# A change to a kernel

A Trainium2 kernel in raw Bass. Each change is traced through the code before it is run; then its result is given, and at the end why.

## The kernel

This version passes the check below. Parts that the changes do not touch are left out, as marked.

~~~python
from contextlib import ExitStack
import concourse.bass as bass
from concourse import mybir
F32 = mybir.dt.float32
BF16 = mybir.dt.bfloat16
I32 = mybir.dt.int32
U32 = mybir.dt.uint32
ALU = mybir.AluOpType
ACT = mybir.ActivationFunctionType
AX = mybir.AxisListType.X
P = 128
BANK = 512
RSQRT_SEED = 0x5F3759DF
NEWTON = 3
RSQRT_OPS = 3 + 3 * NEWTON
def attention_moe_kernel(nc, x, ctx, Wq, bq, Wk, bk, Wv, bv, Wo, bo, gamma, beta,
                         Wg, W1, W2, W3, Ws1, Ws2, Ws3, out):
    B, S, D = x.shape
    SK = ctx.shape[1]
    HD = Wq.shape[1]
    DH = 64
    NH = HD // DH
    E, _, H = W1.shape
    HS = Ws1.shape[1]
    TOPK = 4
    EPS_LN, EPS_ATT = 1e-5, 1e-3
    T = B * S
    KC = D // P
    HP = HD // P
    HK = NH * SK
    CK = (HK + P - 1) // P
    HKP = CK * P
    BK = B * SK
    HB = BANK // SK
    SB = -(-NH // HB)
    TG = 4
    GT = TG * P
    NT = T // P
    NG = NT // TG
    CAP = 4 * T * TOPK // E
    REG = CAP + P
    DUMMY = E * REG
    TRASH = DUMMY + P
    ROW = D + 2 * E
    Y_AT, W_AT = D, D + E
    NX = 8
    BLOCKS = -(-((T * TOPK + E * (P - 1)) // P) // NX) * NX
    LAG = 3
    TURNS = BLOCKS // NX
    YPAIRS = TOPK * T
    YROWS = YPAIRS + 2 * E * P
    EW = 3 * D
    EARLY = 5
    MID = NG // 2
    RING = 4
# ... lines 56 to 58 left out
    lists = nc.dram_tensor("expert_lists", [TRASH + P, ROW], F32, kind="Internal").ap()
    xn2T_d = nc.dram_tensor("xn2T_d", [NG, P, KC * GT], F32, kind="Internal").ap()
    x2_d = nc.dram_tensor("x2_d", [T, D], F32, kind="Internal").ap()
    y_d = nc.dram_tensor("y_d", [YROWS, D], F32, kind="Internal").ap()
    with ExitStack() as stack:
        def sb(name, shape, dt=F32, scope=stack):
            return scope.enter_context(nc.sbuf_tensor(name, shape, dt))
        def sem(name):
            return stack.enter_context(nc.semaphore(name))
# ... lines 68 to 70 left out
        AVO = KC * HK + CK * D
        avo = big[:, a_at:a_at + B * AVO].rearrange("p (b n) -> p b n", b=B)
        A = avo[:, :, 0:KC * HK].rearrange("p b (k n) -> p k b n", k=KC)
        VO = avo[:, :, KC * HK:AVO].rearrange("p b (c n) -> p b c n", c=CK)
        MIDDLE = (a_at + (B - 1) * AVO) // EW
# ... lines 76 to 79 left out
        before = sb("before", [P, P], BF16)
# ... lines 81 to 99 left out
        before_sum = sb("before_sum", [P, 2, E], BF16)
# ... lines 101 to 106 left out
        NB = 3 * HP + KC
# ... lines 108 to 163 left out
        prob = sb("prob", [P, TG, E], scope=p1)
# ... lines 165 to 169 left out
        gsum = sb("gsum", [P, E], scope=p1)
# ... lines 171 to 197 left out
        psum = stack.enter_context(nc.psum_tensor("psum", [P, 8 * BANK], F32))
        def bank(i, n=1):
            return psum[:, i * BANK:(i + n) * BANK]
# ... lines 201 to 230 left out
        def wait(eng, name, n):
            if not isinstance(n, int) or n > 0:
                eng.wait_ge(s[name] if isinstance(name, str) else name, n)
        def counter(eng, name, first, by):
            due = eng.alloc_register(f"due_{name}")
            eng.reg_mov(due, first)
            def wait_due(n):
                if isinstance(n, int):
                    wait(eng, name, n)
                else:
                    eng.wait_ge(s[name], due)
                    eng.reg_add(due, due, by)
            return wait_due
        def ago(j, p, d):
            return j + (p - d) // 2, (p - d) % 2
        def live(j, p):
            return not isinstance(j, int) or 0 <= 2 * j + p < NG
        def tile_ago(j, p, t, d):
            return (*ago(j, p, -((t - d) // TG)), (t - d) % TG)
        def num(j, p, t=None):
            return j * 2 + p if t is None else j * (2 * TG) + (p * TG + t)
        def wrap(n, size):
            return n % size
        def phase1(eng, step):
            for g in range(2):
                for t in range(TG):
                    step(0, g, t)
            with eng.Fori(1, NG // 2) as j:
                for p in range(2):
                    for t in range(TG):
                        step(j, p, t)
        def drain(step, first, last):
            for n in range(first, last + 1):
                step(NG // 2, n // TG, n % TG)
        def turns(eng, stages, order, load_turn=None):
            def turn(i, qs, skip):
                of_turn = load_turn(i) if load_turn else None
                for q in qs:
                    for lag in order:
                        if not skip(q, lag):
                            stages[lag](i + (q - lag) // NX, (q - lag) % NX, of_turn and of_turn(q, lag))
            turn(0, range(NX), lambda q, lag: q < lag)
            with eng.Fori(1, TURNS) as i:
                turn(i, range(NX), lambda q, lag: False)
            turn(TURNS, range(LAG), lambda q, lag: q >= lag)
        def table(eng, name, row, n, max_val):
            regs = [eng.alloc_register(f"{name}{k}") for k in range(n)]
            def load_turn(i):
                eng.reg_load(regs, tab[row:row + 1, bass.ds(i * NX, n)])
                values = [eng.snap(r, min_val=0, max_val=max_val) for r in regs]
                return lambda q, lag: values[q - lag + LAG] if q - lag + LAG < n else None
# ... lines 282 to 302 left out
        def p0_bank(q):
            return bank(number[q] % 8)
        def phase0_over(eng):
            eng.wait_ge(s["ln1_ready"], 1)
            eng.wait_ge(s["p0_act"], len(moved_by["act"]))
            eng.wait_ge(s["p0_dve"], len(moved_by["dve"]))
# ... lines 309 to 355 left out
            def step(j, p, t):
                jn, pn = ago(j, p, -1)
                if live(j, p):
                    wait(sp, "xn_ready", num(j, p, t) + 1)
                    load_x(jn, pn, t)
                if live(j, p):
                    sp.dma_start(y_d[bass.ds(num(j, p, t) * GT, GT), :].rearrange("(p r) d -> p r d", p=P),
                                 zero[:, :].unsqueeze(1).to_broadcast([P, TG, D])).then_inc(s["zeroed"], 16)
                if t == 2 and live(j, p):
                    wait(sp, "x2_ready", num(*ago(j, p, 1)) * TG)
                    sp.dma_start(xres[:, p, :, :], xt[bass.ds(num(j, p) * GT, GT), :]
                                 .rearrange("(t p) d -> p t d", p=P)).then_inc(ld_xres[p], 16)
                if t == 3 and live(*ago(j, p, 1)):
                    jh, ph = ago(j, p, 1)
                    wait(sp, "x2_ready", (num(jh, ph) + 1) * TG)
                    sp.dma_start(x2_d[bass.ds(num(jh, ph) * GT, GT), :].rearrange("(t p) d -> p t d", p=P),
                                 x2[:, ph, :, :]).then_inc(x2_stored[ph], 16)
                if t == 1 and live(*ago(j, p, 2)):
                    jh, ph = ago(j, p, 2)
                    wait(sp, "xn2T_sbuf", (num(jh, ph) + 1) * 2)
                    sp.dma_start(xn2T_d[bass.ds(num(jh, ph), 1), :, :].rearrange("o p n -> (o p) n"),
                                 xn2T[:, :, :].rearrange("p k n -> p (k n)")).then_inc(s["xn2T_stored"], 16)
# ... lines 378 to 435 left out
            def load_turn(i, of_turn):
                for q in range(NX):
                    wait(sp, "xbT_psum", (i - 1) * NX + (q + 1))
                    wait(sp, "yrow_ready", (i - 1) * NX + (q + 1))
                    wait(sp, "eh_ready", (i - 1) * NX + (q + 1))
                    sp.dma_start(xblk[:, q, :], lists[bass.ds(of_turn(q, 0), P), :]).then_inc(ld_x[q], 16)
# ... lines 442 to 478 left out
        def _(pool):
# ... lines 480 to 508 left out
            pool.affine_select(out=upto[:, :, :], in_=upto[:, :, :], compare_op=ALU.is_ge, fill=0.0, base=0,
                               pattern=[[1, E], [-1, E]], channel_multiplier=0).then_inc(s["upto_ready"], 1)
            pool.wait_ge(s["ld_bc"], 32)
            slots_due = counter(pool, "slot_ready", 1, 1)
            def step(j, p, t):
                if live(j, p):
                    wait(pool, "inverted", num(j, p, t) + 1)
                    e3 = sm[:, t % 2, 0:HK].rearrange("p (h k) -> p h k", h=NH)
                    pool.tensor_tensor(e3, e3, sinv[:, t % 2, :].unsqueeze(2).to_broadcast([P, NH, SK]), ALU.mult
                                       ).then_inc(s["probs_ready"], 1)
                if t == 0 and live(*ago(j, p, 1)):
                    jh, ph = ago(j, p, 1)
                    wait(pool, ld_xres[ph], (jh + 1) * 16)
                    pool.tensor_tensor(xres[:, ph, :, :], xres[:, ph, :, :],
                                       beta_b[:, :].unsqueeze(1).to_broadcast([P, TG, D]), ALU.add
                                       ).then_inc(s["xb_ready"], 1)
                if t >= 2 and live(*ago(j, p, 2)):
                    jh, ph = ago(j, p, 2)
                    if t == 2:
                        wait(pool, "rows_ready", (num(jh, ph) + 1) * TG)
                        wait(pool, "rows_of_y_ready", num(jh, ph) + 1)
                        wait(pool, "weights_ready", num(jh, ph) + 1)
                        slots_due(num(jh, ph) + 1)
                    for tt in ((0, 1) if t == 2 else (2, 3)):
                        for k in range(TOPK):
                            pool.indirect_dma_start(
                                out=lists, out_offset=bass.IndirectOffsetOnAxis(ap=slot[:, ph, tt, k:k + 1], axis=0),
                                in_=rows[:, ph, tt, :], in_offset=None).then_inc(lists_ready[ph], 16)
            phase1(pool, step)
            drain(step, 0, 2 * TG - 1)
            pool.wait_ge(s["zeroed"], 16 * NT)
            outputs_due = counter(pool, "eo_ready", NX + 1, 1)
            def scatter_block(i, q):
                wait(pool, "yrow_ready", i * NX + (q + 1))
                outputs_due(i * NX + (q + 1))
                pool.indirect_dma_start(
                    out=y_d, out_offset=bass.IndirectOffsetOnAxis(ap=yrow[:, q:q + 1], axis=0),
                    in_=eo[:, q, :], in_offset=None).then_inc(scattered[q], 16)
# ... lines 547 to 551 left out
        def p0_copy(eng, dst, src, bias=None):
# ... lines 553 to 585 left out
        def _(act):
# ... lines 587 to 593 left out
            def norm_x(j, p, t):
                wait(act, "ln1g_ready", num(j, p) + 1)
                wait(act, "res_ready", num(j, p, t) + (1 - TG))
                wait(act, ld_xin[t], (num(j, p) + 1) * 16)
                nc.scalar.activation(xn[:, t, :], xin[:, t, :], ACT.Identity, scale=ln1g[:, p, t, 0:1],
                                     bias=ln1g[:, p, t, 1:2]).then_inc(s["xn_ready"], 1)
            def move_xnT(j, p, t):
                wait(act, "scores_psum", (num(j, p, t) - 1) * SB)
                wait(act, "xt_psum", num(j, p, t) + 1)
                nc.scalar.activation(xnT[:, t % 2, :, :].rearrange("p k n -> p (k n)"), pt_ps[:, HKP:HKP + D], ACT.Copy
                                     ).then_inc(s["xnT_sbuf"], 1)
            def move_xn2T(jh, ph, half):
                g = num(jh, ph)
                wait(act, "xn2T_stored", g * 16)
                wait(act, "xn2T_psum", g * 2 + (half + 1))
                nc.scalar.activation(xn2T[:, :, half * 2 * P:(half + 1) * 2 * P],
                                     m_ps.rearrange("p (k n) -> p k n", k=KC), ACT.Copy).then_inc(s["xn2T_sbuf"], 1)
# ... lines 611 to 615 left out
            def step(j, p, t):
                jh, ph = ago(j, p, 1)
                j2, p2 = ago(j, p, 2)
                if t == 1 and live(j2, p2):
                    wait(act, "slot_e_ready", num(j2, p2))
                    wait(act, "prefix_psum", num(j2, p2) + 1)
                    nc.scalar.activation(pos[:, :, :].rearrange("p t e -> p (t e)"), m_ps[:, 0:TG * E], ACT.Copy
                                         ).then_inc(s["pos_sbuf"], 1)
                if t == 3 and live(jh, ph):
                    move_xn2T(jh, ph, 0)
                jn, pn, tn = tile_ago(j, p, t, -1)
                if live(j, p) and live(jn, pn):
                    move_xnT(jn, pn, tn)
                if t == 0 and live(j2, p2):
                    wait(act, "lshifted", num(j2, p2) + 1)
                    nc.scalar.activation(lexp[:, :, :], lexp[:, :, :], ACT.Exp).then_inc(s["lexped"], 1)
                if live(j, p):
                    n = num(j, p, t)
                    wait(act, "inverted", n - 1)
                    wait(act, "pt_psum", (n - 1) * 3)
                    for h in range(NH):
                        if h % HB == 0:
                            wait(act, "nmax_ready", n * 2 + (1 if h < 2 * HB else 2))
                        last = nc.scalar.activation(sm[:, t % 2, h * SK:(h + 1) * SK], head_scores(h, h + 1), ACT.Exp,
                                                    bias=nmax[:, t % 2, h:h + 1], accum_out=ssum[:, t % 2, h:h + 1])
                        if h % HB == HB - 1 or h == NH - 1:
                            last.then_inc(s["exped"], 1)
                if t == 3 and live(jh, ph):
                    move_xn2T(jh, ph, 1)
                jm, pm, tm = tile_ago(j, p, t, 1)
                if live(jm, pm):
                    m = num(jm, pm, tm)
                    for c in range(0, CK, 4):
                        wait(act, "out_psum", m - 1)
                        wait(act, "pt_psum", m * 3 + (c // 4 + 1))
                        k = min(4, CK - c)
                        nc.scalar.activation(pT[:, tm % 2, c:c + k, :].rearrange("p c n -> p (c n)"),
                                             pt_ps[:, c * P:(c + k) * P], ACT.Copy).then_inc(s["pT_sbuf"], 1)
                jx, px, tx = tile_ago(j, p, t, -2)
                if live(jx, px):
                    norm_x(jx, px, tx)
                if t == 3 and live(jh, ph):
                    wait(act, "lshifted", num(jh, ph))
                    wait(act, "logits_psum", num(jh, ph) + 1)
                    nc.scalar.activation(logits[:, :, :].rearrange("p t e -> p (t e)"), m_ps[:, 0:TG * E], ACT.Copy
                                         ).then_inc(s["logits_sbuf"], 1)
                if t == 2 and live(jh, ph):
                    for tt in range(TG):
                        wait(act, lists_ready[ph], jh * (16 * TG * TOPK))
                        wait(act, "nmr3_ready", num(jh, ph) + 1)
                        nc.scalar.activation(rows[:, ph, tt, 0:D], x2[:, ph, tt, :], ACT.Identity,
                                             scale=nw3[:, 2, tt:tt + 1], bias=nmr3[:, tt:tt + 1]
                                             ).then_inc(s["rows_ready"], 1)
            phase1(act, step)
            drain(step, 0, 1)
            def shared_silu(g, c):
                wait(act, "s_gated", (g - 1) * 2 + (c + 1))
                wait(act, "s_psum", g * 2 + (c + 1))
                nc.scalar.activation((sg if g < MID else sg_end)[:, c, :], bank(c), ACT.Silu).then_inc(s["s_silu"], 1)
            act.wait_ge(s["pt_psum"], NT * 3)
            shared_silu(0, 0)
            shared_silu(0, 1)
            drain(step, 2, TG)
            shared_silu(1, 0)
            drain(step, TG + 1, 2 * TG - 1)
            shared_silu(1, 1)
            for g in range(2, MID):
                for c in range(KC):
# ... lines 684 to 698 left out
        def rsqrt(dve, name, base, var, eps, w):
            def after(i):
                dve.wait_ge(s[name], base + i)
            nc.vector.tensor_scalar(w[:, 0, :], var, eps, None, ALU.add).then_inc(s[name], 1)
            after(1)
            nc.vector.tensor_scalar(w[:, 1, :].bitcast(I32), w[:, 0, :].bitcast(I32), 1, None, ALU.logical_shift_right
                                    ).then_inc(s[name], 1)
            after(2)
            nc.vector.tensor_scalar(w[:, 2, :].bitcast(I32), w[:, 1, :].bitcast(I32), -1.0, float(RSQRT_SEED),
                                    ALU.mult, ALU.add).then_inc(s[name], 1)
            for k in range(NEWTON):
                after(3 + 3 * k)
                nc.vector.tensor_tensor(w[:, 3, :], w[:, 2, :], w[:, 2, :], ALU.mult).then_inc(s[name], 1)
                after(4 + 3 * k)
                nc.vector.scalar_tensor_tensor(w[:, 1, :], w[:, 3, :], -0.5, w[:, 0, :], ALU.mult, ALU.mult
                                               ).then_inc(s[name], 1)
                after(5 + 3 * k)
                nc.vector.scalar_tensor_tensor(w[:, 2, :], w[:, 1, :], 1.5, w[:, 2, :], ALU.add, ALU.mult
                                               ).then_inc(s[name], 1)
        @block.vector
        def _(dve):
# ... lines 720 to 765 left out
            def group_ln1(j, p):
                wait(dve, "xn_ready", (num(j, p) - 1) * TG)
                nc.vector.tensor_scalar(ln1g[:, p, :, :], ln1[:, bass.ds(wrap(num(j, p), NG) * TG, TG), :], 1.0, None, ALU.mult
                                        ).then_inc(s["ln1g_ready"], 1)
            dve.wait_ge(s["ln1_ready"], 1)
            group_ln1(0, 0)
            phase0_over(dve)
            nc.vector.memset(sm[:, :, HK:HKP], 0.0).then_inc(s["pad_ready"], 1)
            res_stats_due = counter(dve, "res_stats", 2 * TG, TG)
            x2_stats_due = counter(dve, "x2_stats", 2 * TG, TG)
            probs_due = counter(dve, "prob_ready", 1, 1)
            tops_due = counter(dve, "top_ready", TG, TG)
            def second_norm(jh, ph):
                g = num(jh, ph)
                res_stats_due((g + 1) * TG)
                for t in range(TG):
                    nc.vector.bn_aggr(mv2[:, t, :], st2[:, t, :]).then_inc(s["mv2_ready"], 1)
                for t in range(TG):
                    wait(dve, "mv2_ready", g * TG + (t + 1))
                    wait(dve, "x2_ready", (g - 1) * TG + (t + 1))
                    nc.vector.scalar_tensor_tensor(scaled[:, t, :], res[:, t, :], mv2[:, t, 0:1], gamma_b[:, :],
                                                   ALU.subtract, ALU.mult).then_inc(s["scaled_ready"], 1)
                rsqrt(dve, "ln2_step", g * RSQRT_OPS, mv2[:, :, 1], EPS_ATT, nw2)
            def third_norm(jh, ph):
                g = num(jh, ph)
                wait(dve, "xb_ready", g + 1)
                wait(dve, "ln2_step", (g + 1) * RSQRT_OPS)
                for t in range(TG):
                    wait(dve, "scaled_ready", g * TG + (t + 1))
                    wait(dve, x2_stored[ph], jh * 16)
                    wait(dve, "rows_ready", (g - 1) * TG)
                    nc.vector.scalar_tensor_tensor(x2[:, ph, t, :], scaled[:, t, :], nw2[:, 2, t:t + 1],
                                                   xres[:, ph, t, :], ALU.mult, ALU.add).then_inc(s["x2_ready"], 1)
                for t in range(TG):
                    wait(dve, "x2_ready", g * TG + (t + 1))
                    nc.vector.bn_stats(st3[:, t, :], x2[:, ph, t, :]).then_inc(s["x2_stats"], 1)
                x2_stats_due((g + 1) * TG)
                for t in range(TG):
                    nc.vector.bn_aggr(mv3[:, t, :], st3[:, t, :]).then_inc(s["mv3_ready"], 1)
                wait(dve, "rows_ready", g * TG)
                wait(dve, "mv3_ready", (g + 1) * TG)
                rsqrt(dve, "ln3_step", g * RSQRT_OPS, mv3[:, :, 1], EPS_LN, nw3)
                wait(dve, "ln3_step", (g + 1) * RSQRT_OPS)
                nc.vector.scalar_tensor_tensor(nmr3[:, :], mv3[:, :, 0], -1.0, nw3[:, 2, :], ALU.mult, ALU.mult
                                               ).then_inc(s["nmr3_ready"], 1)
            def over_e(a):
                return a.unsqueeze(2).to_broadcast([P, TG, E])
            def shift_logits(jh, ph):
                g = num(jh, ph)
                wait(dve, "logits_sbuf", g + 1)
                nc.vector.tensor_reduce(lmax[:, :], logits[:, :, :], AX, ALU.max).then_inc(s["lmax_ready"], 1)
                wait(dve, "lmax_ready", g + 1)
                nc.vector.tensor_tensor(lexp[:, :, :], logits[:, :, :], over_e(lmax[:, :]), ALU.subtract
                                        ).then_inc(s["lshifted"], 1)
            def choose(jh, ph):
                g = num(jh, ph)
                wait(dve, "lexped", g + 1)
                nc.vector.tensor_reduce(lsum[:, :], lexp[:, :, :], AX, ALU.add).then_inc(s["lsum_ready"], 1)
                wait(dve, "lsum_ready", g + 1)
                nc.vector.reciprocal(linv[:, :], lsum[:, :]).then_inc(s["linv_ready"], 1)
                wait(dve, "linv_ready", g + 1)
                nc.vector.tensor_tensor(prob[:, :, :], lexp[:, :, :], over_e(linv[:, :]), ALU.mult
                                        ).then_inc(s["prob_ready"], 1)
                probs_due(g + 1)
                for t in range(TG):
                    nc.vector.max(top[:, t, :], prob[:, t, :]).then_inc(s["top_ready"], 1)
                tops_due((g + 1) * TG)
                for t in range(TG):
                    nc.vector.max_index(topi[:, t, :], top[:, t, :], prob[:, t, :]).then_inc(s["topi_ready"], 1)
                wait(dve, "topi_ready", (g + 1) * TG)
                nc.vector.tensor_copy(topf[:, :, :], topi[:, :, 0:TOPK]).then_inc(s["topf_ready"], 1)
                wait(dve, "topf_ready", g + 1)
                nc.vector.tensor_tensor(onehot[:, :, :, :].rearrange("p t k e -> p (t k) e"),
                                        iota_e[:, :].unsqueeze(1).to_broadcast([P, TG * TOPK, E]),
                                        topf[:, :, :].rearrange("p t k -> p (t k)").unsqueeze(2)
                                        .to_broadcast([P, TG * TOPK, E]), ALU.is_equal).then_inc(s["onehot_ready"], 1)
                wait(dve, "onehot_ready", g + 1)
                with nc.allow_low_precision(reason="sums of at most one 1"):
                    nc.vector.tensor_reduce(mask[:, :, :], onehot[:, :, :, :].rearrange("p t k e -> p t e k"), AX,
                                            ALU.add).then_inc(s["mask_ready"], 1)
                wait(dve, "mask_ready", g + 1)
                nc.vector.tensor_reduce(gsum[:, :], mask[:, :, :].rearrange("p t e -> p e t"), AX, ALU.add
                                        ).then_inc(s["gsum_ready"], 1)
                wait(dve, "pair_ready", g)
                nc.vector.tensor_tensor(pairs_e[:, :, :, :].rearrange("p t k e -> p (t k) e"),
                                        onehot[:, :, :, :].rearrange("p t k e -> p (t k) e"),
                                        pair[:, :, :].rearrange("p t k -> p (t k)").unsqueeze(2)
                                        .to_broadcast([P, TG * TOPK, E]), ALU.mult).then_inc(s["pairs_e_ready"], 1)
                wait(dve, "prefix_psum", g)
                wait(dve, "gsum_ready", g + 1)
                nc.vector.tensor_tensor(before_sum[:, 1 - ph, :], before_sum[:, ph, :], gsum[:, :], ALU.add
                                        ).then_inc(s["earlier_ready"], 1)
                wait(dve, "pairs_e_ready", g + 1)
                nc.vector.tensor_scalar(pair[:, :, :], pair[:, :, :], float(GT), None, ALU.add).then_inc(s["pair_ready"], 1)
                wait(dve, lists_ready[ph], jh * (16 * TG * TOPK))
                with nc.allow_low_precision(reason="whole numbers, sums of one of them and zeros"):
                    nc.vector.tensor_reduce(rows[:, ph, :, Y_AT:W_AT].bitcast(I32),
                                            pairs_e[:, :, :, :].rearrange("p t k e -> p t e k"), AX, ALU.add
                                            ).then_inc(s["rows_of_y_ready"], 1)
                nc.vector.tensor_tensor(rows[:, ph, :, W_AT:ROW], prob[:, :, :], mask[:, :, :], ALU.mult
                                        ).then_inc(s["weights_ready"], 1)
            def place(jh, ph):
                g = num(jh, ph)
                wait(dve, "pos_sbuf", g + 1)
                nc.vector.tensor_scalar(valid[:, :, :], pos[:, :, :], float(CAP), None, ALU.is_lt
                                        ).then_inc(s["valid_ready"], 1)
                nc.vector.tensor_tensor(base_e[:, :, :], pos[:, :, :],
                                        region[:, :].unsqueeze(1).to_broadcast([P, TG, E]), ALU.add
                                        ).then_inc(s["base_ready"], 1)
                wait(dve, "base_ready", g + 1)
                nc.vector.tensor_tensor(slot_e[:, :, :], base_e[:, :, :], valid[:, :, :], ALU.mult
                                        ).then_inc(s["slot_e_ready"], 1)
                wait(dve, "slot_e_ready", g + 1)
                nc.vector.tensor_tensor(picked[:, :, :, :], onehot[:, :, :, :],
                                        slot_e[:, :, :].unsqueeze(2).to_broadcast([P, TG, TOPK, E]), ALU.mult
                                        ).then_inc(s["picked_ready"], 1)
                wait(dve, "picked_ready", g + 1)
                nc.vector.tensor_reduce(slotf[:, :, :], picked[:, :, :, :], AX, ALU.add).then_inc(s["slotf_ready"], 1)
                wait(dve, "slotf_ready", g + 1)
                nc.vector.tensor_scalar(slot[:, ph, :, :], slotf[:, :, :], trash_p[:, 0:1], None, ALU.add
                                        ).then_inc(s["slot_ready"], 1)
            def step(j, p, t):
                n = num(j, p, t)
                heads = "p (h k) -> p h k"
                if t == 0 and live(*ago(j, p, 2)):
                    shift_logits(*ago(j, p, 2))
                if live(j, p):
                    wait(dve, "exped", (n - 1) * SB)
                    for i, (h0, h1) in enumerate(((0, 2 * HB), (2 * HB, NH))):
                        wait(dve, "scores_psum", n * SB + 2 + i)
                        sc = (scores_ps[:, 0:2 * BANK].rearrange("p (b n) -> p b n", b=2)[:, :, 0:HB * SK]
                              .rearrange("p b (h k) -> p b h k", h=HB) if i == 0 else
                              head_scores(h0, h1).rearrange(heads, h=h1 - h0))
                        mx = nmax[:, t % 2, h0:h1]
                        nc.vector.tensor_reduce(mx.rearrange("p (b h) -> p b h", b=2) if i == 0 else mx, sc, AX, ALU.max,
                                                negate=True).then_inc(s["nmax_ready"], 1)
                if t == 1 and live(*ago(j, p, -1)) and live(j, p):
                    group_ln1(*ago(j, p, -1))
                if t == 0 and live(*ago(j, p, 2)):
                    choose(*ago(j, p, 2))
                if t == 1 and live(*ago(j, p, 2)):
                    place(*ago(j, p, 2))
                if t == 2 and live(*ago(j, p, 1)):
                    third_norm(*ago(j, p, 1))
                jm, pm, tm = tile_ago(j, p, t, 2)
                if live(jm, pm):
                    m = num(jm, pm, tm)
                    wait(dve, "scaled_ready", m + 1 - TG)
                    wait(dve, "out_psum", m + 1)
                    nc.vector.tensor_tensor(res[:, tm, :], o_ps[:, 0:D], xn[:, tm, :], ALU.add
                                            ).then_inc(s["res_ready"], 1)
                    wait(dve, "res_ready", m + 1)
                    nc.vector.bn_stats(st2[:, tm, :], res[:, tm, :]).then_inc(s["res_stats"], 1)
                if t == 1 and live(*ago(j, p, 1)):
                    second_norm(*ago(j, p, 1))
                if live(j, p):
                    wait(dve, "probs_ready", n - 1)
                    wait(dve, "exped", (n + 1) * SB)
                    nc.vector.reciprocal(sinv[:, t % 2, :], ssum[:, t % 2, :]).then_inc(s["inverted"], 1)
            phase1(dve, step)
            drain(step, 0, 2)
            def shared_gate(g, c):
                wait(dve, "z_psum", g * 2)
                wait(dve, "s_silu", g * 2 + (c + 1))
                sg_in, sh_out = (sg, sh) if g < MID else (sg_end, sh_end)
                nc.vector.tensor_tensor(sh_out[:, c, :], sg_in[:, c, :], bank(2 + c), ALU.mult).then_inc(s["s_gated"], 1)
            def add_shared(g):
                if g < MID:
                    wait(dve, ld_x2g[g % 2], g // 2 * 16 + 16)
                for half in range(2):
                    wait(dve, "z_psum", g * 2 + (half + 1))
                    to = x2g[g % 2][:, 2 * half:2 * half + 2, :] if g < MID else base[:, g * TG + 2 * half:g * TG + 2 * half + 2, :]
                    to = to.rearrange("p t d -> p (t d)")
                    nc.vector.tensor_tensor(to, to, bank(4 + half), ALU.add).then_inc(s["z_added"], 1)
            dve.wait_ge(s["pt_psum"], NT * 3)
            shared_gate(0, 0)
            shared_gate(0, 1)
            drain(step, 3, TG)
            shared_gate(1, 0)
            add_shared(0)
            drain(step, TG + 1, 2 * TG - 1)
            tab_ops = [0]
            def tab_op(ins):
                ins.then_inc(s["tab_step"], 1)
                tab_ops[0] += 1
                dve.wait_ge(s["tab_step"], tab_ops[0])
# ... lines 952 to 1036 left out
        def _(pe):
            mm = nc.tensor.matmul
            def transpose(out, in_):
                n = in_.shape[0]
                return nc.tensor.transpose(out, in_, ident[0:n, 0:n])
# ... lines 1042 to 1098 left out
            def batch(j, p):
                return j
            def step(j, p, t):
# ... lines 1102 to 1115 left out
                def transpose_rows(jr, pr, half):
                    for tt in range(2):
                        for k in range(KC):
                            last = transpose(m_ps[:, (k * 2 + tt) * P:(k * 2 + tt + 1) * P],
                                             rows[:, pr, half * 2 + tt, k * P:(k + 1) * P])
                    last.then_inc(s["xn2T_psum"], 1)
                if t == 1 and live(j2, p2):
                    wait(pe, "earlier_ready", num(j2, p2))
                    wait(pe, "logits_sbuf", num(j2, p2) + 1)
                    wait(pe, "mask_ready", num(j2, p2) + 1)
                    for tt in range(TG):
                        counts = m_ps[:, tt * E:(tt + 1) * E]
                        mm(counts, before[:, :], mask[:, tt, :], start=True, stop=False)
                        for earlier in range(tt):
                            mm(counts, onesb[:, :], mask[:, earlier, :], start=False, stop=False)
                        last = mm(counts, onesb[:, :], before_sum[:, p2, :], start=False, stop=True)
                    last.then_inc(s["prefix_psum"], 1)
                if t == 3 and live(jh, ph):
                    wait(pe, "pos_sbuf", num(jh, ph))
                    wait(pe, "rows_ready", num(jh, ph) * TG + 2)
                    transpose_rows(jh, ph, 0)
                jm, pm, tm = tile_ago(j, p, t, 1)
                jn, pn, tn = tile_ago(j, p, t, -1)
                if live(jn, pn) and live(j, p):
# ... lines 1140 to 1148 left out
                        last = mm(o_ps[:, 0:D], pT[:, to % 2, c, :], VO[:, bass.ds(batch(jo, po), 1), c, :],
                                  start=c == 0, stop=c == CK - 1)
                    last.then_inc(s["out_psum"], 1)
                if t == 3 and live(jh, ph):
                    wait(pe, "xn2T_sbuf", num(jh, ph) * 2 + 1)
                    wait(pe, "rows_ready", num(jh, ph) * TG + 4)
                    transpose_rows(jh, ph, 1)
                if live(jm, pm):
                    m = num(jm, pm, tm)
                    wait(pe, "pT_sbuf", m * 3)
                    wait(pe, "xnT_sbuf", min(m + 3, NT + 1) if isinstance(m, int) else m + 3)
                    wait(pe, "probs_ready", m + 1)
                    for c in range(CK):
                        last = transpose(pt_ps[:, c * P:(c + 1) * P], sm[:, tm % 2, c * P:(c + 1) * P])
                        if c % 4 == 3 or c == CK - 1:
                            last.then_inc(s["pt_psum"], 1)
                if t == 3 and live(jh, ph):
                    wait(pe, "xn2T_sbuf", num(jh, ph) * 2 + 2)
                    for tt in range(TG):
                        for k in range(KC):
                            last = mm(m_ps[:, tt * E:(tt + 1) * E], xn2T[:, k, tt * P:(tt + 1) * P], wg[:, k, :],
                                      start=k == 0, stop=k == KC - 1)
                    last.then_inc(s["logits_psum"], 1)
            phase1(pe, step)
            drain(step, 0, 1)
# ... lines 1174 to 1176 left out
            def s_up(g, c):
                if g < MID:
                    wait(pe, ld_xg[g % 2], g // 2 * 16 + 16)
                else:
                    wait(pe, ld_xg_end, 16 * (NG - MID))
                wait(pe, "s_gated", (g - 1) * 2 + (c + 1))
                xT = xg[:, g % 2, :, :] if g < MID else xg_end[g - MID]
                for n in range(2):
                    for k in range(KC):
                        last = mm(bank(2 * n + c), ws13[:, k, n * HS + c * P:n * HS + (c + 1) * P], xT[:, k, :],
                                  start=k == 0, stop=k == KC - 1)
                last.then_inc(s["s_psum"], 1)
            def s_down(g):
                wait(pe, "s_gated", g * 2 + 2)
                hT = sh if g < MID else sh_end
                for t in range(TG):
                    if t % 2 == 0:
                        wait(pe, "z_added", (g - 1) * 2 + (t // 2 + 1))
                    for c in range(KC):
                        last = mm(bank(4 + t // 2)[:, t % 2 * D:(t % 2 + 1) * D], hT[:, c, t * P:(t + 1) * P],
                                  ws2[:, c, :], start=c == 0, stop=c == KC - 1)
                    if t % 2:
                        last.then_inc(s["z_psum"], 1)
            s_up(0, 0)
            s_up(0, 1)
            drain(step, 2, TG - 1)
            s_up(1, 0)
            s_down(0)
            drain(step, TG, 2 * TG - 1)
            pe.wait_ge(s["earlier_ready"], NG)
            pe.wait_ge(s["pos_sbuf"], NG)
            mm(m_ps[:, 0:E], onesb[:, :], before_sum[:, NG % 2, :], start=True, stop=True).then_inc(s["count_psum"], 1)
            s_up(1, 1)
            s_up(2, 0)
# ... lines 1211 to 1261 left out
TAB_OPS = 21
_INS = ["x", "ctx_1024"] + ["L0_xattn_" + n for n in ("Wq", "bq", "Wk", "bk", "Wv", "bv", "Wo", "bo", "gamma", "beta")] \
    + ["L0_ffn_" + n for n in ("Wg", "W1", "W2", "W3", "Ws1", "Ws2", "Ws3")]
def kernel(**inputs):
# ... lines 1266 to 1271 left out
    for name in _INS:
        a = _np.ascontiguousarray(inputs[name])
        arrays[f"in_{name}"] = a
        args.append(nc.dram_tensor(f"in_{name}", a.shape, _mybir.dt.from_np(a.dtype), kind="ExternalInput").ap())
    shape = inputs["x"].shape
    args.append(nc.dram_tensor("out_y", shape, _mybir.dt.float32, kind="ExternalOutput").ap())
# ... lines 1278 to 1281 left out
~~~

## The check

Each version is built for the chip and then run in the instruction-level simulator with its race detector on. The run must end, and the outputs must be finite and agree with the reference within bounds. A version can fail by a data race, a semaphore race, a deadlock, NaN or inf, wrong values, a read of memory that it has not written, or a refusal by the build. The simulator fills memory that was never written with NaN and refuses most reads of bytes that still belong to an earlier tile.

## Change 1, to the kernel above

~~~diff
--- before.py
+++ after.py
@@ -251,17 +251,17 @@
             return j * 2 + p if t is None else j * (2 * TG) + (p * TG + t)
         def wrap(n, size):
             return n % size
-        def phase1(eng, step):
-            for g in range(2):
+        def phase1(eng, step, first=1):
+            for g in range(2 * first):
                 for t in range(TG):
-                    step(0, g, t)
-            with eng.Fori(1, NG // 2) as j:
+                    step(g // 2, g % 2, t)
+            with eng.Fori(first, NG // 2) as j:
                 for p in range(2):
                     for t in range(TG):
                         step(j, p, t)
         def drain(step, first, last):
             for n in range(first, last + 1):
-                step(NG // 2, n // TG, n % TG)
+                step(NG // 2 + n // (2 * TG), n // TG % 2, n % TG)
         def turns(eng, stages, order, load_turn=None):
             def turn(i, qs, skip):
                 of_turn = load_turn(i) if load_turn else None
@@ -522,20 +522,20 @@
                     pool.tensor_tensor(xres[:, ph, :, :], xres[:, ph, :, :],
                                        beta_b[:, :].unsqueeze(1).to_broadcast([P, TG, D]), ALU.add
                                        ).then_inc(s["xb_ready"], 1)
-                if t >= 2 and live(*ago(j, p, 2)):
-                    jh, ph = ago(j, p, 2)
-                    if t == 2:
+                if t in (1, 2) and live(*ago(j, p, 3)):
+                    jh, ph = ago(j, p, 3)
+                    if t == 1:
                         wait(pool, "rows_ready", (num(jh, ph) + 1) * TG)
                         wait(pool, "rows_of_y_ready", num(jh, ph) + 1)
                         wait(pool, "weights_ready", num(jh, ph) + 1)
                         slots_due(num(jh, ph) + 1)
-                    for tt in ((0, 1) if t == 2 else (2, 3)):
+                    for tt in ((0, 1) if t == 1 else (2, 3)):
                         for k in range(TOPK):
                             pool.indirect_dma_start(
                                 out=lists, out_offset=bass.IndirectOffsetOnAxis(ap=slot[:, ph, tt, k:k + 1], axis=0),
                                 in_=rows[:, ph, tt, :], in_offset=None).then_inc(lists_ready[ph], 16)
-            phase1(pool, step)
-            drain(step, 0, 2 * TG - 1)
+            phase1(pool, step, 2)
+            drain(step, 0, 2 * TG + 2)
             pool.wait_ge(s["zeroed"], 16 * NT)
             outputs_due = counter(pool, "eo_ready", NX + 1, 1)
             def scatter_block(i, q):
@@ -616,17 +616,17 @@
             def step(j, p, t):
                 jh, ph = ago(j, p, 1)
                 j2, p2 = ago(j, p, 2)
-                if t == 1 and live(j2, p2):
+                if t == 3 and live(j2, p2):
                     wait(act, "slot_e_ready", num(j2, p2))
                     wait(act, "prefix_psum", num(j2, p2) + 1)
                     nc.scalar.activation(pos[:, :, :].rearrange("p t e -> p (t e)"), m_ps[:, 0:TG * E], ACT.Copy
                                          ).then_inc(s["pos_sbuf"], 1)
-                if t == 3 and live(jh, ph):
-                    move_xn2T(jh, ph, 0)
+                if t == 0 and live(j2, p2):
+                    move_xn2T(j2, p2, 0)
                 jn, pn, tn = tile_ago(j, p, t, -1)
                 if live(j, p) and live(jn, pn):
                     move_xnT(jn, pn, tn)
-                if t == 0 and live(j2, p2):
+                if t == 1 and live(j2, p2):
                     wait(act, "lshifted", num(j2, p2) + 1)
                     nc.scalar.activation(lexp[:, :, :], lexp[:, :, :], ACT.Exp).then_inc(s["lexped"], 1)
                 if live(j, p):
@@ -640,8 +640,8 @@
                                                     bias=nmax[:, t % 2, h:h + 1], accum_out=ssum[:, t % 2, h:h + 1])
                         if h % HB == HB - 1 or h == NH - 1:
                             last.then_inc(s["exped"], 1)
-                if t == 3 and live(jh, ph):
-                    move_xn2T(jh, ph, 1)
+                if t == 0 and live(j2, p2):
+                    move_xn2T(j2, p2, 1)
                 jm, pm, tm = tile_ago(j, p, t, 1)
                 if live(jm, pm):
                     m = num(jm, pm, tm)
@@ -654,12 +654,12 @@
                 jx, px, tx = tile_ago(j, p, t, -2)
                 if live(jx, px):
                     norm_x(jx, px, tx)
-                if t == 3 and live(jh, ph):
-                    wait(act, "lshifted", num(jh, ph))
-                    wait(act, "logits_psum", num(jh, ph) + 1)
+                if t == 0 and live(j2, p2):
+                    wait(act, "lshifted", num(j2, p2))
+                    wait(act, "logits_psum", num(j2, p2) + 1)
                     nc.scalar.activation(logits[:, :, :].rearrange("p t e -> p (t e)"), m_ps[:, 0:TG * E], ACT.Copy
                                          ).then_inc(s["logits_sbuf"], 1)
-                if t == 2 and live(jh, ph):
+                if t == 3 and live(jh, ph):
                     for tt in range(TG):
                         wait(act, lists_ready[ph], jh * (16 * TG * TOPK))
                         wait(act, "nmr3_ready", num(jh, ph) + 1)
@@ -675,9 +675,9 @@
             act.wait_ge(s["pt_psum"], NT * 3)
             shared_silu(0, 0)
             shared_silu(0, 1)
-            drain(step, 2, TG)
+            drain(step, 2, TG + 1)
             shared_silu(1, 0)
-            drain(step, TG + 1, 2 * TG - 1)
+            drain(step, TG + 2, 2 * TG - 1)
             shared_silu(1, 1)
             for g in range(2, MID):
                 for c in range(KC):
@@ -785,8 +785,11 @@
                     wait(dve, "x2_ready", (g - 1) * TG + (t + 1))
                     nc.vector.scalar_tensor_tensor(scaled[:, t, :], res[:, t, :], mv2[:, t, 0:1], gamma_b[:, :],
                                                    ALU.subtract, ALU.mult).then_inc(s["scaled_ready"], 1)
+            def second_scale(jh, ph):
+                g = num(jh, ph)
+                wait(dve, "mv2_ready", (g + 1) * TG)
                 rsqrt(dve, "ln2_step", g * RSQRT_OPS, mv2[:, :, 1], EPS_ATT, nw2)
-            def third_norm(jh, ph):
+            def residual(jh, ph):
                 g = num(jh, ph)
                 wait(dve, "xb_ready", g + 1)
                 wait(dve, "ln2_step", (g + 1) * RSQRT_OPS)
@@ -796,12 +799,16 @@
                     wait(dve, "rows_ready", (g - 1) * TG)
                     nc.vector.scalar_tensor_tensor(x2[:, ph, t, :], scaled[:, t, :], nw2[:, 2, t:t + 1],
                                                    xres[:, ph, t, :], ALU.mult, ALU.add).then_inc(s["x2_ready"], 1)
+            def third_norm(jh, ph):
+                g = num(jh, ph)
                 for t in range(TG):
                     wait(dve, "x2_ready", g * TG + (t + 1))
                     nc.vector.bn_stats(st3[:, t, :], x2[:, ph, t, :]).then_inc(s["x2_stats"], 1)
                 x2_stats_due((g + 1) * TG)
                 for t in range(TG):
                     nc.vector.bn_aggr(mv3[:, t, :], st3[:, t, :]).then_inc(s["mv3_ready"], 1)
+            def third_scale(jh, ph):
+                g = num(jh, ph)
                 wait(dve, "rows_ready", g * TG)
                 wait(dve, "mv3_ready", (g + 1) * TG)
                 rsqrt(dve, "ln3_step", g * RSQRT_OPS, mv3[:, :, 1], EPS_LN, nw3)
@@ -832,6 +839,8 @@
                 tops_due((g + 1) * TG)
                 for t in range(TG):
                     nc.vector.max_index(topi[:, t, :], top[:, t, :], prob[:, t, :]).then_inc(s["topi_ready"], 1)
+            def mark(jh, ph):
+                g = num(jh, ph)
                 wait(dve, "topi_ready", (g + 1) * TG)
                 nc.vector.tensor_copy(topf[:, :, :], topi[:, :, 0:TOPK]).then_inc(s["topf_ready"], 1)
                 wait(dve, "topf_ready", g + 1)
@@ -844,17 +853,19 @@
                     nc.vector.tensor_reduce(mask[:, :, :], onehot[:, :, :, :].rearrange("p t k e -> p t e k"), AX,
                                             ALU.add).then_inc(s["mask_ready"], 1)
                 wait(dve, "mask_ready", g + 1)
+                wait(dve, "prefix_psum", g)
                 nc.vector.tensor_reduce(gsum[:, :], mask[:, :, :].rearrange("p t e -> p e t"), AX, ALU.add
                                         ).then_inc(s["gsum_ready"], 1)
+                wait(dve, "gsum_ready", g + 1)
+                nc.vector.tensor_tensor(before_sum[:, 1 - ph, :], before_sum[:, ph, :], gsum[:, :], ALU.add
+                                        ).then_inc(s["earlier_ready"], 1)
+            def label(jh, ph):
+                g = num(jh, ph)
                 wait(dve, "pair_ready", g)
                 nc.vector.tensor_tensor(pairs_e[:, :, :, :].rearrange("p t k e -> p (t k) e"),
                                         onehot[:, :, :, :].rearrange("p t k e -> p (t k) e"),
                                         pair[:, :, :].rearrange("p t k -> p (t k)").unsqueeze(2)
                                         .to_broadcast([P, TG * TOPK, E]), ALU.mult).then_inc(s["pairs_e_ready"], 1)
-                wait(dve, "prefix_psum", g)
-                wait(dve, "gsum_ready", g + 1)
-                nc.vector.tensor_tensor(before_sum[:, 1 - ph, :], before_sum[:, ph, :], gsum[:, :], ALU.add
-                                        ).then_inc(s["earlier_ready"], 1)
                 wait(dve, "pairs_e_ready", g + 1)
                 nc.vector.tensor_scalar(pair[:, :, :], pair[:, :, :], float(GT), None, ALU.add).then_inc(s["pair_ready"], 1)
                 wait(dve, lists_ready[ph], jh * (16 * TG * TOPK))
@@ -887,8 +898,9 @@
             def step(j, p, t):
                 n = num(j, p, t)
                 heads = "p (h k) -> p h k"
-                if t == 0 and live(*ago(j, p, 2)):
-                    shift_logits(*ago(j, p, 2))
+                g1, g2, g3 = (ago(j, p, d) for d in (1, 2, 3))
+                if t == 1 and live(*g2):
+                    shift_logits(*g2)
                 if live(j, p):
                     wait(dve, "exped", (n - 1) * SB)
                     for i, (h0, h1) in enumerate(((0, 2 * HB), (2 * HB, NH))):
@@ -899,14 +911,17 @@
                         mx = nmax[:, t % 2, h0:h1]
                         nc.vector.tensor_reduce(mx.rearrange("p (b h) -> p b h", b=2) if i == 0 else mx, sc, AX, ALU.max,
                                                 negate=True).then_inc(s["nmax_ready"], 1)
+                if t == 0 and live(*g3):
+                    place(*g3)
                 if t == 1 and live(*ago(j, p, -1)) and live(j, p):
                     group_ln1(*ago(j, p, -1))
-                if t == 0 and live(*ago(j, p, 2)):
-                    choose(*ago(j, p, 2))
-                if t == 1 and live(*ago(j, p, 2)):
-                    place(*ago(j, p, 2))
-                if t == 2 and live(*ago(j, p, 1)):
-                    third_norm(*ago(j, p, 1))
+                if t == 1 and live(*g2):
+                    choose(*g2)
+                if t == 2 and live(*g1):
+                    second_scale(*g1)
+                    residual(*g1)
+                if t == 3 and live(*g1):
+                    third_scale(*g1)
                 jm, pm, tm = tile_ago(j, p, t, 2)
                 if live(jm, pm):
                     m = num(jm, pm, tm)
@@ -916,13 +931,19 @@
                                             ).then_inc(s["res_ready"], 1)
                     wait(dve, "res_ready", m + 1)
                     nc.vector.bn_stats(st2[:, tm, :], res[:, tm, :]).then_inc(s["res_stats"], 1)
-                if t == 1 and live(*ago(j, p, 1)):
-                    second_norm(*ago(j, p, 1))
                 if live(j, p):
                     wait(dve, "probs_ready", n - 1)
                     wait(dve, "exped", (n + 1) * SB)
                     nc.vector.reciprocal(sinv[:, t % 2, :], ssum[:, t % 2, :]).then_inc(s["inverted"], 1)
-            phase1(dve, step)
+                if t == 1 and live(*g2):
+                    mark(*g2)
+                if t == 1 and live(*g1):
+                    second_norm(*g1)
+                if t == 2 and live(*g1):
+                    third_norm(*g1)
+                if t == 3 and live(*g2):
+                    label(*g2)
+            phase1(dve, step, 2)
             drain(step, 0, 2)
             def shared_gate(g, c):
                 wait(dve, "z_psum", g * 2)
@@ -940,10 +961,10 @@
             dve.wait_ge(s["pt_psum"], NT * 3)
             shared_gate(0, 0)
             shared_gate(0, 1)
-            drain(step, 3, TG)
+            drain(step, 3, TG + 1)
             shared_gate(1, 0)
             add_shared(0)
-            drain(step, TG + 1, 2 * TG - 1)
+            drain(step, TG + 2, 2 * TG)
             tab_ops = [0]
             def tab_op(ins):
                 ins.then_inc(s["tab_step"], 1)
@@ -1119,7 +1140,7 @@
                             last = transpose(m_ps[:, (k * 2 + tt) * P:(k * 2 + tt + 1) * P],
                                              rows[:, pr, half * 2 + tt, k * P:(k + 1) * P])
                     last.then_inc(s["xn2T_psum"], 1)
-                if t == 1 and live(j2, p2):
+                if t == 2 and live(j2, p2):
                     wait(pe, "earlier_ready", num(j2, p2))
                     wait(pe, "logits_sbuf", num(j2, p2) + 1)
                     wait(pe, "mask_ready", num(j2, p2) + 1)
@@ -1130,10 +1151,10 @@
                             mm(counts, onesb[:, :], mask[:, earlier, :], start=False, stop=False)
                         last = mm(counts, onesb[:, :], before_sum[:, p2, :], start=False, stop=True)
                     last.then_inc(s["prefix_psum"], 1)
-                if t == 3 and live(jh, ph):
-                    wait(pe, "pos_sbuf", num(jh, ph))
-                    wait(pe, "rows_ready", num(jh, ph) * TG + 2)
-                    transpose_rows(jh, ph, 0)
+                if t == 0 and live(j2, p2):
+                    wait(pe, "pos_sbuf", num(j2, p2))
+                    wait(pe, "rows_ready", num(j2, p2) * TG + 2)
+                    transpose_rows(j2, p2, 0)
                 jm, pm, tm = tile_ago(j, p, t, 1)
                 jn, pn, tn = tile_ago(j, p, t, -1)
                 if live(jn, pn) and live(j, p):
@@ -1149,10 +1170,10 @@
                         last = mm(o_ps[:, 0:D], pT[:, to % 2, c, :], VO[:, bass.ds(batch(jo, po), 1), c, :],
                                   start=c == 0, stop=c == CK - 1)
                     last.then_inc(s["out_psum"], 1)
-                if t == 3 and live(jh, ph):
-                    wait(pe, "xn2T_sbuf", num(jh, ph) * 2 + 1)
-                    wait(pe, "rows_ready", num(jh, ph) * TG + 4)
-                    transpose_rows(jh, ph, 1)
+                if t == 0 and live(j2, p2):
+                    wait(pe, "xn2T_sbuf", num(j2, p2) * 2 + 1)
+                    wait(pe, "rows_ready", num(j2, p2) * TG + 4)
+                    transpose_rows(j2, p2, 1)
                 if live(jm, pm):
                     m = num(jm, pm, tm)
                     wait(pe, "pT_sbuf", m * 3)
@@ -1162,8 +1183,8 @@
                         last = transpose(pt_ps[:, c * P:(c + 1) * P], sm[:, tm % 2, c * P:(c + 1) * P])
                         if c % 4 == 3 or c == CK - 1:
                             last.then_inc(s["pt_psum"], 1)
-                if t == 3 and live(jh, ph):
-                    wait(pe, "xn2T_sbuf", num(jh, ph) * 2 + 2)
+                if t == 0 and live(j2, p2):
+                    wait(pe, "xn2T_sbuf", num(j2, p2) * 2 + 2)
                     for tt in range(TG):
                         for k in range(KC):
                             last = mm(m_ps[:, tt * E:(tt + 1) * E], xn2T[:, k, tt * P:(tt + 1) * P], wg[:, k, :],
@@ -1199,10 +1220,10 @@
                         last.then_inc(s["z_psum"], 1)
             s_up(0, 0)
             s_up(0, 1)
-            drain(step, 2, TG - 1)
+            drain(step, 2, TG)
             s_up(1, 0)
             s_down(0)
-            drain(step, TG, 2 * TG - 1)
+            drain(step, TG + 1, 2 * TG - 1)
             pe.wait_ge(s["earlier_ready"], NG)
             pe.wait_ge(s["pos_sbuf"], NG)
             mm(m_ps[:, 0:E], onesb[:, :], before_sum[:, NG % 2, :], start=True, stop=True).then_inc(s["count_psum"], 1)
~~~

### Trace

**Step 1. Hunks in order.**
- `phase1` gains `first`: groups 0 to 2*first-1 unrolled with Python ints, then `Fori(first, NG // 2)`. `drain` can pass 2*TG steps.
- Pool: scatters to `lists` move from (g+2, t=2,3) to (g+3, t=1,2), with `phase1(pool, step, 2)` and drain 0..10. They touch `rows`, `slot`, `lists_ready`.
- ACT: `pos` copy moves to (g+2,3), `move_xn2T` and the logits copy to (g+2,0), `lexp` exp to (g+2,1), `rows` to (g+1,3). Drain cuts move.
- DVE: `second_norm`, `third_norm` and `choose` are split into `second_scale`, `residual`, `third_scale`, `mark` and `label`. Placements move, `place` goes to (g+3,0), and `phase1(dve, step, 2)` with drains to 8.
- PE: prefix moves to (g+2,2); row transposes and logits, all in `m_ps`, move to (g+2,0). Drain cuts move.

`counter`, its four DVE creations and the Pool `slots_due` creation do not appear in the diff.

**Step 2. m_ps rotation.** For group g, PE does half 0, half 1 and logits at (g+2,0), then prefix at (g+2,2). Half 0 waits `pos_sbuf` num(g), half 1 waits `xn2T_sbuf` 2g+1, logits 2g+2, and prefix waits `logits_sbuf` g+1. Each PE write into `m_ps` therefore follows ACT's previous read. ACT's reads wait `xn2T_psum`, `logits_psum` and `prefix_psum`. This closes, the first trip g=0 included.

**Step 3. Does anything deadlock on the new placement?** `place(g)` at DVE (g+3,0) waits `pos_sbuf` g+1, given by ACT at (g+2,3). ACT there waits `prefix_psum` g+1, from PE (g+2,2), which waits `mask_ready` g+1 from `mark(g)` at the end of DVE (g+2,1). `mark(g)` waits only for prefix g, one group earlier. ACT `rows` of g at (g+1,3) wait for scatters of g-2 issued at Pool (g+1,1) and (g+1,2), whose slots come from `place(g-2)` at (g+1,0). Every edge goes back in step order, so no cycle shows.

**Step 4. before_sum and mask.** `mark(g)` writes `before_sum[:, 1 - ph, :]` while prefix g may read `before_sum[:, p2, :]`, the other half. The next writer of that half waits `prefix_psum` g+1. `mask` is overwritten by `mark(g)` at (g+2,1), after `place(g-1)` at (g+2,0) waited `pos_sbuf` g, which ACT sets after prefix g-1 ended. Both close.

**Step 5. onehot, x2, rows.** `onehot` of g is read by `label` at (g+2,3) and `place` at (g+3,0), before `mark(g+1)` at (g+3,1). `x2[ph]` is overwritten by `residual(g)` after `x2_stored[ph]` and `rows_ready` (g-1)*TG. `rows` writers wait `lists_ready`. These close.

**Step 6. The counters under first=2.** `wait_due(n)` has two branches: an int goes to `wait(eng, name, n)` and leaves the register alone. A symbolic n ignores its value: `eng.wait_ge(s[name], due)`, then `reg_add(due, due, by)`. The register's first value must therefore equal the n of the first looped call.

Before the change the loop began at j=1. `choose` first ran there with g=0, so `probs_due` needed 1 and `tops_due` 4: the constants `1` and `TG`. `second_norm` and `third_norm` began with g=1, needing 8: `2 * TG`. All matched.

After the change DVE unrolls j=0 and j=1 with ints. The loop begins at j=2:
- (2,0,1): `choose` has g = num(1,0) = 2. `probs_due(3)` should wait for `prob_ready` 3; the register still holds 1.
- `tops_due(12)` should wait for 12; the register holds 4.
- (2,0,1): `second_norm` has g=3, needing `res_stats` 16; the register holds 8.
- (2,0,2): `third_norm` has g=3, needing `x2_stats` 16; the register holds 8.

The next trip adds `by`, so every DVE wait stays two groups behind through the loop. Drain passes ints and is correct again.

Does the loop run? `for g in range(2, MID)` and the constant use `s_up(2, 0)` suggest more than two pairs of groups; `batch` returns j, one batch per pair. The exact NG is not printed, but `Fori(2, NG // 2)` is meant as the steady state.

**Step 7. Does another wait cover the lost ones?** In `choose`:
`nc.vector.tensor_tensor(prob[:, :, :], ...).then_inc(s["prob_ready"], 1)`, `probs_due(g + 1)`, `nc.vector.max(top[:, t, :], prob[:, t, :])`.
At g=2, `prob_ready` is already 2 from groups 0 and 1, so waiting for 1 passes at once. Nothing stands between the writer of `prob` and its reader. Same for `max` writing `top` and `max_index` reading it, with `topi_ready` waited only later. In `third_norm`, `x2_stats_due` is the only wait between `bn_stats` into `st3` and `bn_aggr`; the preceding `x2_ready` waits do not cover it.

Is queue order enough on one engine? The Trainium skill's VectorE page says the pipeline drain does not make a same-engine read-after-write safe: without a semaphore, data just written can be read stale. The dependency is unordered.

**Step 8. The milder counters.** `res_stats_due` is late, but between the last `bn_stats` into `st2` and `second_norm` stand `mark`'s waits on DVE results issued after it, so on DVE's strict FIFO that one appears covered. Pool's `slots_due` starts at 1, where (2,0,1) has g=1 and needs 2. Pool has waited `inverted` for tile (g+3,1), whose reciprocal DVE issues after `place(g)`, so the slot write is probably covered too.

**Step 9. Weighing.** Step 3 found no cycle and the buffers of steps 2, 4 and 5 are closed. The unchanged counter seeds leave `prob`, `top` and `st3` read with no effective wait, on every schedule, from the first looped trip. The race detector is expected to report this first, before any wrong value shows. The main remaining doubt is whether it treats two VectorE instructions in a row as ordered. The forecast is a data race.

Verdict before the run: it fails with a data race (chance of passing: 4 in 100).

### Result

The version failed with a data race.

~~~text
RaceCondition: Single-core race (core 0)
READ(prob) without proper synchronization with prior op WRITE(prob) which is DVE instruction #428, but this READ is only synchronized with DVE instructions through #427.
Prior Instruction I-3818 : DVE TensorTensor wait:S[linv_ready]>=R[DVE_tmp_3782] out=[dt.float32@prob_set:[[128, 128], [1, 128]]] in=[dt.float32@lexp_set:[[128, 128], [1, 128]], dt.float32@linv_set:[[4, 128], [1, 4], [0, 32]]] op=AluOpType.mult  update:S[prob_ready]++1
Current Instruction I-3821 : DVE Max out=[dt.float32@top_set:[[32, 128], [1, 8]]] in=[dt.float32@prob_set:[[128, 128], [1, 32]]]  update:S[top_ready]++1
~~~

## Trying a fix

Steps 6 and 7 found this: Max I-3821 reads `prob`, synchronized only through DVE #427, while TensorTensor I-3818 wrote it as #428. Each counter needs its first looped count: `prob_ready` 3, `top_ready` 12, both statistics 16, and step 8's `slot_ready` 2.

~~~diff
--- before.py
+++ after.py
@@ -510,5 +510,5 @@
                                pattern=[[1, E], [-1, E]], channel_multiplier=0).then_inc(s["upto_ready"], 1)
             pool.wait_ge(s["ld_bc"], 32)
-            slots_due = counter(pool, "slot_ready", 1, 1)
+            slots_due = counter(pool, "slot_ready", 2, 1)
             def step(j, p, t):
                 if live(j, p):
@@ -772,8 +772,8 @@
             phase0_over(dve)
             nc.vector.memset(sm[:, :, HK:HKP], 0.0).then_inc(s["pad_ready"], 1)
-            res_stats_due = counter(dve, "res_stats", 2 * TG, TG)
-            x2_stats_due = counter(dve, "x2_stats", 2 * TG, TG)
-            probs_due = counter(dve, "prob_ready", 1, 1)
-            tops_due = counter(dve, "top_ready", TG, TG)
+            res_stats_due = counter(dve, "res_stats", 4 * TG, TG)
+            x2_stats_due = counter(dve, "x2_stats", 4 * TG, TG)
+            probs_due = counter(dve, "prob_ready", 3, 1)
+            tops_due = counter(dve, "top_ready", 3 * TG, TG)
             def second_norm(jh, ph):
                 g = num(jh, ph)
~~~

Each register now equals `n` at its first symbolic call and grows by the count of one group, so every looped wait covers its own writer. The increments awaited come earlier in step order, so the larger counts should not deadlock. The stricter `slot_ready` wait follows `place`. The remaining risk is a second fault hidden by this one, perhaps in the moved tail or in left-out lines, but the printed handshakes appear closed. Chance of passing: 85 in 100.

The patched version passed the check.

The run confirms that the five seeds together pass the check; the patched version was not run on a chip. "The increments awaited come earlier in step order" is inexact: only those of `slot_ready` all come from an earlier step. For the four DVE counters the last increment awaited comes from the same step, from an instruction earlier in DVE's own order, so those waits can still be met. The patch cures the fault and gives up no part of the change: it restores the waits the code already asked for. No run tested a seed alone, so the `res_stats` and `slot_ready` seeds, whose waits step 8 held to be probably covered otherwise, are not proven necessary. The seeds remain constants, tied by hand to `phase1`'s `first`.

## Why change 1 failed

The deciding rule is in `wait_due`: a symbolic count is ignored and the register is used, so its first value must equal the count of the first looped call. Before the change the loops began at j=1 and the seeds matched, which protected these reads.

The Trainium skill says that a dependent VectorE read without a semaphore can be stale, but that one intervening DVE op removed it. The first `Max` reads columns 0 to 31 of 128, while the stale columns measured there were the last ones written. Harm on a chip is thus unclear (not run).

The trace in hindsight. The forecast was right, and step 6 decided it. Its "The next trip adds `by`" is inexact: each call adds `by`, and a trip makes two calls, one for each `p`; the lag of two groups is right.

Step 3 is false twice. "`mark(g)` waits only for prefix g": it also waits `topi_ready`, `topf_ready`, `onehot_ready`, `mask_ready` and `gsum_ready`. "Every edge goes back in step order": ACT at (g+2,1) waits `lshifted` from DVE in the same step.

That the loop runs was partly inferred, as NG is not printed; the symbolic wait `linv_ready>=R[DVE_tmp_3782]` supports it. The message settles step 9's doubt: the detector does not take two VectorE instructions in a row as ordered. The `top` and `st3` faults were not reported; the patched version's seeds remove them.

To carry over. When a change moves iterations out of a runtime loop or shifts a stage, recompute the first value of every register-held wait count from the first looped call, since unrolled calls with plain ints do not advance it.
